# A change to a kernel

A Trainium2 kernel in raw Bass. Each change is traced through the code before it is run; then its result is given, and at the end why.

## The inputs

From the reference program:

~~~python
kernel_name = 'mk_gnn_resnorm_d2_gnn_r8_f32ec6'
~~~

The reference program's inputs, by name, type and shape:

~~~text
x: float32 [6250, 256]
src: int32 [106250]
dst: int32 [106250]
edge_weight1: float32 [106250, 1]
L0_gnn_mW1: float32 [513, 256]
L0_gnn_mb1: float32 [256]
L0_gnn_ln_g: float32 [256]
L0_gnn_ln_b: float32 [256]
L0_gnn_mW2: float32 [256, 256]
L0_gnn_mb2: float32 [256]
L0_gnn_uW1: float32 [512, 256]
L0_gnn_ub1: float32 [256]
L0_gnn_uW2: float32 [256, 256]
L0_gnn_ub2: float32 [256]
L1_gnn_W: float32 [256, 256]
L1_gnn_b: float32 [256]
~~~

## The kernel

This version passes the check below. Parts that the changes do not touch are left out, as marked.

~~~python
import concourse.bass as bass
from concourse import mybir
from contextlib import ExitStack
N = 6250
D = 256
E = 106250
P = 128
H = D // P
LN_EPS = 1e-5
QT = 4
TILES = -(-E // P)
CHUNKS = -(-TILES // P)
FULL = E // P
REST = E - FULL * P
NB = 125
BLOCKS = N // NB
QUADS = -(-(TILES + BLOCKS - 1) // QT)
VISITS = QUADS * QT
ROWS = N + NB
PAD = N
SUMROWS = 50 * P
TABLES = QT
PARTS = 3
CW = D + 1
ROUND = 1.5 * 2.0 ** 23
MAGIC = 0x5F3759DF
XSLOTS = 4
NEWTON = 3
NEWTON_OPS = 3 + 3 * NEWTON
TILE_QUADS = -(-TILES // QT)
RING = 64
# ... lines 32 to 36 left out
def gnn(nc, x, src, dst, edge_w, mW1, mb1, ln_g, ln_b, mW2, mb2, uW1, ub1, uW2, ub2, W, b, out):
# ... lines 38 to 41 left out
    p_tab = nc.dram_tensor("p_tab", (ROWS, D), f32, kind="Internal").ap()
    rec_tab = nc.dram_tensor("rec_tab", (CHUNKS * P * P, 3), f32, kind="Internal").ap()
    x1_tab = nc.dram_tensor("x1_tab", (ROWS, D), f32, kind="Internal").ap()
    loc_tab = nc.dram_tensor("loc_tab", (1, VISITS * P), bf16, kind="Internal").ap()
    wgt_tab = nc.dram_tensor("wgt_tab", (PARTS, VISITS * P), bf16, kind="Internal").ap()
    sums = [nc.dram_tensor(f"sum_{r}", (SUMROWS, D), f32, kind="Internal").ap() for r in range(TABLES)]
    with ExitStack() as ctx:
        def sb(name, shape, dt=f32):
            return ctx.enter_context(nc.sbuf_tensor(name, shape, dt))
        def sem(name):
            return ctx.enter_context(nc.semaphore(name))
        ident = sb("ident", [P, P])
# ... lines 54 to 59 left out
        b2r = sb("b2r", [P, D], bf16)
# ... lines 61 to 74 left out
        vloc = sb("vloc", [P, VISITS])
        vtab = sb("vtab", [P, VISITS], i32)
        vblk, vslot, tslot = (vtab[32 * i:32 * i + 1, :] for i in range(3))
        esrc = sb("esrc", [P, CHUNKS * P], i32)
        ekey = sb("ekey", [P, CHUNKS * P])
        ekeyh = sb("ekeyh", [P, 2, CHUNKS * P], bf16)
# ... lines 81 to 90 left out
        def cut(shape, dt=f32, parts=P):
            n = 1
            for m in shape:
                n *= m
            words = n if dt != bf16 else n // 2
            ap = arena[:, at_[0]:at_[0] + words]
            at_[0] += words
            assert at_[0] <= at_[1], at_
            ap = ap if dt == f32 else ap.bitcast(dt)
            names = "abcd"[:len(shape)]
            ap = ap.rearrange(f"p ({' '.join(names)}) -> p {' '.join(names)}", **dict(zip(names, shape)))
            return ap[0:parts]
# ... lines 103 to 105 left out
        msg = cut([2, QT, D])
        tot = cut([2, QT, D])
# ... lines 108 to 113 left out
        pick = cut([2, 2, VISITS])
        vdst = cut([VISITS])
        wrest = cut([2, VISITS])
        viota = cut([VISITS])
        viota_i = cut([VISITS]).bitcast(i32)
        VCH = -(-VISITS // P)
        locv = cut([VCH, P], bf16)
        wleft = cut([VCH, P])
        wvis = cut([PARTS, VCH, P], bf16)
# ... lines 123 to 125 left out
        pxin = cut([XSLOTS, D], parts=NB)
        prow = cut([2, D], parts=NB)
        qres = cut([2, D], parts=NB)
        w1cf = cut([2, D])
        w1cp = cut([PARTS, D], bf16)
        b2f = cut([3, D])
        b2p = cut([PARTS, D], bf16)
        zeros = cut([D])
        nextp = cut([P])
        wrap = cut([P])
        region(BIG_W + RING0_W, WORK_W)
        blk = cut([2, TABLES, D])
        half = cut([2, 2, D])
        agg = cut([2, D])
# ... lines 140 to 146 left out
        assert LATE + 3328 <= BIG_W + RING0_W
        u1 = cut([2 * H, D])
        u2 = cut([H, D])
        ub1b = cut([D])
        ub2b = cut([D])
        wl = cut([H, D])
        wt = cut([H, D])
        blb = cut([D])
        scr = sb("scr", [P, QT, P])
        key = sb("key", [P, 2, QT])
        keyh = sb("keyh", [P, 2, 2, QT], bf16)
        dup = sb("dup", [P, 2, QT])
        dif = sb("dif", [P, 2, QT, 2])
        sidx = sb("sidx", [P, 2, QT], i32)
        bst = sb("bst", [P, 2, QT, 6])
        mom = sb("mom", [P, 2, 5, QT])
        nwt = sb("nwt", [P, 2, 4, QT])
        tnum_i = sb("tnum_i", [P, CHUNKS], i32)
# ... lines 165 to 181 left out
        ps = ctx.enter_context(nc.psum_tensor("ps", [P, 8, 512], f32))
        PM, PZ, PP, PK = 0, 2, 4, 6
        def flat(ap):
            return ap.rearrange("p a b -> p (a b)")
# ... lines 186 to 191 left out
        s_const, s_constc, s_zeroed, s_pad = sem("s_const"), sem("s_constc"), sem("s_zeroed"), sem("s_pad")
        s_edges, s_weights, s_tables = sem("s_edges"), sem("s_weights"), sem("s_tables")
        s_ends, s_tile, s_prev, s_range = sem("s_ends"), sem("s_tile"), sem("s_prev"), sem("s_range")
        s_done_g, s_count, s_blk, s_pick, s_picked, s_visit = (sem("s_done_g"), sem("s_count"), sem("s_blk"),
                                                               sem("s_pick"), sem("s_picked"), sem("s_visit"))
        s_bias, s_wpart, s_wrow, s_wtr, s_wt = sem("s_bias"), sem("s_wpart"), sem("s_wrow"), sem("s_wtr"), sem("s_wt")
        s_xload = [sem(f"s_xload{i}") for i in range(XSLOTS)]
        s_xt, s_xtev, s_pqmm, s_prow, s_q1, s_qr, s_q2, s_q3 = (
            sem("s_xt"), sem("s_xtev"), sem("s_pqmm"), sem("s_prow"), sem("s_q1"), sem("s_qr"), sem("s_q2"), sem("s_q3"))
        s_pst = [sem("s_pst0"), sem("s_pst1")]
        s_turn_pool, s_turn_dve, s_turn_act = sem("s_turn_pool"), sem("s_turn_dve"), sem("s_turn_act")
        s_down, s_flag, f_ends, f_tile, f_prev, f_range = (sem("s_down"), sem("s_flag"), sem("f_ends"), sem("f_tile"),
                                                           sem("f_prev"), sem("f_range"))
        f_seq, f_count, f_based, f_ready, f_copied, f_done, f_load, f_back = (
            sem("f_seq"), sem("f_count"), sem("f_based"), sem("f_ready"), sem("f_copied"), sem("f_done"), sem("f_load"),
            sem("f_back"))
        s_xrows, s_x1st, s_out, s_ones = sem("s_xrows"), sem("s_x1st"), sem("s_out"), sem("s_ones")
        s_slots, s_esrct, s_esrc = sem("s_slots"), sem("s_esrct"), sem("s_esrc")
# ... lines 210 to 216 stand in the diff
                 "omm", "oadd", "res", "stat", "mom", "newt", "norm"]
        k = [{n: sem(f"b{l}_{n}") for n in BLOCK} for l in range(2)]
# ... lines 219 to 226 stand in the diff
            with eng.Fori(lo // by, hi // by) as it:
                for k_ in range(by):
                    step(it * by + k_, k_ % slots)
# ... lines 230 to 235 stand in the diff
                step(q, q % 4)
            with eng.Fori(1, hi // 4) as it:
                for k_ in range(4):
                    step(it * 4 + k_, k_)
            for q in range(hi, TILE_QUADS + 2):
                step(q, q % 4)
# ... lines 242 to 247 left out
        def inverse_root(dve, v, w, sem_, at, beside=lambda i: None):
            nc.vector.tensor_scalar(w[2].bitcast(i32), v.bitcast(i32), 1, None, ALU.logical_shift_right)\
                .then_inc(sem_, 1)
            nc.vector.tensor_scalar(w[1], v, -0.5, None, ALU.mult).then_inc(sem_, 1)
            beside(0)
            dve.wait_ge(sem_, at + 1)
            nc.vector.tensor_scalar(w[3].bitcast(i32), w[2].bitcast(i32), -1.0, float(MAGIC), ALU.mult, ALU.add)\
                .then_inc(sem_, 1)
            beside(1)
            for i in range(NEWTON):
                dve.wait_ge(sem_, at + 3 + 3 * i)
                nc.vector.tensor_tensor(w[2], w[3], w[3], ALU.mult).then_inc(sem_, 1)
                beside(2 + 3 * i)
                dve.wait_ge(sem_, at + 4 + 3 * i)
                nc.vector.tensor_tensor(w[0], w[2], w[1], ALU.mult).then_inc(sem_, 1)
                beside(3 + 3 * i)
                dve.wait_ge(sem_, at + 5 + 3 * i)
# ... lines 265 to 270 stand in the diff
        def tiles_down(eng):
            eng.wait_ge(s_flag, 1)
            return eng.value_load(down_i[0:1, 0:1], min_val=0, max_val=TILES)
        @block.sync
        def _(sp):
            sp.wait_ge(s_pad, 3)
            last, left = CHUNKS - 1, FULL - (CHUNKS - 1) * P
# ... lines 278 to 285 left out
            for dest, arr in ((w1, mW1[0:2 * D, :]), (w2, mW2)):
                sp.dma_start(dest[:, :, :], arr.rearrange("(k p) d -> p k d", p=P)).then_inc(s_weights, 16)
            for dest, row in ((w1cf[:, 0, :], mW1[2 * D:2 * D + 1, :]), (b1b[:, :], mb1), (b2f[:, 0, :], mb2)):
                row = row if len(row.shape) == 2 else row.rearrange("(a n) -> a n", a=1)
                sp.dma_start(dest, row.to_broadcast([P, D])).then_inc(s_weights, 16)
            for a, row in enumerate((ln_g, ln_b)):
# ... lines 292 to 303 stand in the diff
                             rec_tab.rearrange("(k r e) a -> r k (e a)", r=P, e=P)).then_inc(f_load, 16)
            def pq_step(q, k):
                n = q + XSLOTS - 1
                if live(n, BLOCKS):
                    if later(n, XSLOTS):
                        sp.wait_ge(s_xt, q)
                    for a, z in SPLIT:
                        sp.dma_start(pxin[a:z, (k - 1) % XSLOTS, :], x[bass.ds(n * NB + a, z - a), :])\
                            .then_inc(s_xload[(k - 1) % XSLOTS], 16)
                if live(q - 1, BLOCKS):
                    o = (k - 1) % 2
                    sp.wait_ge(s_prow, q)
# ... lines 316 to 322 stand in the diff
                    for v in range(2):
                        place_rows(v, v)
            def place_rows(v, par):
                if later(v, 2):
                    sp.wait_ge(e[0]["qexp"], 2 * (v - 1))
                sp.dma_start(lrow[0:NB, par, :], loc_tab[:, bass.ds(v * (QT * P), QT * P)].to_broadcast([NB, QT * P]))\
# ... lines 329 to 331 left out
            def store_places():
                sp.wait_ge(s_wvis, 5)
# ... lines 334 to 337 left out
                        .then_inc(s_vtab, 16)
                    sp.dma_start(row[whole * P:VISITS, :], held[0:VISITS - whole * P, whole, :]).then_inc(s_vtab, 16)
                sp.wait_ge(s_wpart, 5)
# ... lines 341 to 347 stand in the diff
            message_loop(sp, step_0)
            sp.wait_ge(e[0]["qexp"], 2 * QUADS)
            for g in range(BLOCKS // GROUP):
                for a, z in SPLIT:
                    sp.dma_start(rows[a:z, g * GROUP:(g + 1) * GROUP, 0:D], by_place(x, g)[a:z]).then_inc(s_xrows, 16)
            sp.wait_ge(e[0]["silu"], 2 * TILE_QUADS)
            for dest, arr in ((u1, uW1), (u2, uW2), (wl, W)):
# ... lines 355 to 361 stand in the diff
                for r in range(TABLES):
                    sp.dma_start(blk[:, par, r, :], sums[r][bass.ds(q * NB, P), :]).then_inc(k[0][f"load{par}"], 16)
            steps(sp, BLOCKS, 0, load_0)
# ... lines 365 to 367 left out
            for g in range(BLOCKS // GROUP):
                sp.wait_ge(k[0]["norm"], GROUP * (g + 1))
                store(g, x1_tab[0:N, :], s_x1st)
            sp.wait_ge(s_x1st, STORES)
            def load_1(q, par):
                if later(q, 2):
                    sp.wait_ge(k[1]["res"], q - 1)
                sp.dma_start(xin[:, par, :], x1_tab[bass.ds(q * NB, P), :]).then_inc(k[1][f"load{par}"], 16)
# ... lines 376 to 380 left out
            sp.wait_ge(s_out, STORES)
        @block.gpsimd
        def _(pool):
            nc.gpsimd.memset(loaded[:, 0:2, CHUNKS - 1, :].bitcast(i32), PAD).then_inc(s_pad, 2)
            nc.gpsimd.memset(loaded[:, 2, CHUNKS - 1, :], 0.0).then_inc(s_pad, 1)
# ... lines 386 to 405 left out
            nc.gpsimd.tensor_copy(identh[:, :], ident[:, :]).then_inc(s_const, 1)
# ... lines 407 to 411 left out
            with pool.If(tiles_down(pool) > 0):
                pool.wait_ge(f_ready, 5)
                def place(c):
# ... lines 415 to 418 left out
                    pool.sem_inc(s_turn_pool, 1)
                    pool.indirect_dma_start(
                        out=rec_tab[:, :], out_offset=bass.IndirectOffsetOnAxis(ap=f_slot_i[:, 0:1], axis=0),
                        in_=f_slot[:, :], in_offset=None).then_inc(f_done, 16)
                place(0)
                with pool.Fori(1, W_ALL) as c:
# ... lines 425 to 431 stand in the diff
            pool.wait_ge(s_esrc, 4)
            pool.wait_ge(s_bias, 6)
            pool.wait_ge(s_q3, BLOCKS)
            pool.wait_ge(s_wrow, 16)
            def gather_0(g):
                if g >= 4:
                    pool.wait_ge(e[0]["pre"], QT * (g - 3))
                if g >= RING_QUADS:
                    pool.wait_ge(e[0]["silu"], 2 * (g - RING_QUADS + 1))
                for u in range(QT):
                    tile = g * QT + u
                    pool.indirect_dma_start(
                        out=ring0[:, tile % RING, :], out_offset=None, in_=p_tab[:, :],
                        in_offset=bass.IndirectOffsetOnAxis(ap=esrc[:, tile:tile + 1], axis=0))\
                        .then_inc(e[0][f"gat{g % 4}"], 16)
# ... lines 447 to 462 stand in the diff
            def copy_x(q, par):
                if later(q, 2):
                    pool.wait_ge(k[0]["cols"], q - 1)
                    pool.sem_inc(s_turn_pool, 1)
                nc.gpsimd.tensor_copy(xin[0:NB, par, :], rows[0:NB, bass.ds(q, 1), 0:D]
                                      .rearrange("p a d -> p (a d)")).then_inc(k[0]["xcopy"], 1)
            steps(pool, BLOCKS, 0, copy_x)
            pool.wait_ge(s_x1st, STORES)
            pool.wait_ge(s_tables, 16 * (TABLES + 2))
            pool.wait_ge(s_esrc, 1)
            for tile in range(TILE_QUADS * QT):
                if tile >= RING - BEHIND:
                    pool.wait_ge(e[1]["agg"], tile - (RING - BEHIND) + 1)
                pool.indirect_dma_start(
                    out=ring[:, tile % RING, 0:D], out_offset=None, in_=x1_tab[:, :],
                    in_offset=bass.IndirectOffsetOnAxis(ap=esrc[:, tile:tile + 1], axis=0))\
                    .then_inc(s_ring[tile // QT % 4], 16)
            def add_bias(q, par):
                pool.wait_ge(s_mean, q + 1)
                if later(q, 2):
                    pool.wait_ge(k[1]["res"], q - 1)
                    pool.sem_inc(s_turn_pool, 1)
# ... lines 485 to 488 left out
            for q in range(4 * GROUP, 5 * GROUP):
                nc.gpsimd.tensor_scalar(rows[0:NB, q, 0:D], rows[0:NB, q, 0:D], momb[:, 1, q:q + 1],
                                        nwb[:, 3, q:q + 1], ALU.subtract, ALU.mult).then_inc(s_norm1["pool"], 1)
        @block.tensor
        def _(pe):
            pe.wait_ge(s_const, 10)
            pe.wait_ge(s_weights, 16 * 9)
# ... lines 496 to 520 left out
            pe.wait_ge(s_blk, 1)
            pe.wait_ge(s_edges, 16 * 9)
            for c in range(CHUNKS):
                pe.wait_ge(s_pick, 2 * (c + 1))
                for a in (1, 2):
                    edges = ends[:, 1, c, :] if a == 1 else loaded[:, 2, c, :]
                    for v in range(2):
                        last = nc.tensor.matmul(ps[:, 2 * a + v, 0:HV], edges, pick[:, c % 2, 0, v * HV:(v + 1) * HV],
                                                start=c == 0, stop=c == CHUNKS - 1)
                last.then_inc(s_picked, 1)
# ... lines 531 to 545 stand in the diff
                        pe.wait_ge(s_xtev, q - 1)
                    for h in range(H):
                        last = nc.tensor.transpose(ps[:, PZ + k % 2, h * P:h * P + NB],
                                                   pxin[:, k, h * P:(h + 1) * P], ident[0:NB, 0:NB])
                    last.then_inc(s_xt, 1)
                if live(q - 1, BLOCKS):
                    o = (k - 1) % 2
                    pe.wait_ge(s_xtev, q)
                    if later(q - 1, 2):
                        pe.wait_ge(s_qr, q - 2)
                    for h in range(H):
# ... lines 557 to 563 stand in the diff
                if later(q, 1):
                    pe.wait_ge(s["same"], q)
                for u in range(QT):
                    for i in range(2):
                        last = nc.tensor.matmul(ps[:, PK, u * P:(u + 1) * P],
# ... lines 569 to 571 left out
            def sum_same(q, par):
                pe.wait_ge(s["same"], q + 1)
                pe.wait_ge(s["msg"], q + 1)
# ... lines 575 to 577 left out
                last.then_inc(s["ded"], 1)
            def norm_columns(q, par):
                pe.wait_ge(s["norm"], q + 1)
                if later(q, 1):
                    pe.wait_ge(s["zev"], 2 * q)
                for h in range(H):
# ... lines 584 to 586 left out
                    last.then_inc(s["ztr"], 1)
# ... lines 588 to 684 left out
            def aggregate(q, k_):
                par = k_ % 2
                pe.load(slot_regs, vslot[:, bass.ds(q * QT, QT)])
                at = [pe.snap(reg, min_val=0, max_val=RING - 1) for reg in slot_regs]
# ... lines 689 to 733 left out
        def _(ac):
            def pq_step(q, par):
# ... lines 736 to 742 left out
                if live(q - 1, BLOCKS):
                    ac.wait_ge(s_prow, q)
                    ac.sem_inc(s_turn_act, 1)
                    nc.scalar.activation(big[0:NB, bass.ds(q - 1, 1), 0, :].rearrange("p a d -> p (a d)"),
                                         ps[0:NB, PM + 1 - par, D:2 * D], ACT.Copy).then_inc(s_q1, 1)
                if live(q - 2, BLOCKS):
                    ac.wait_ge(s_qr, q - 1)
                    ac.sem_inc(s_turn_act, 1)
# ... lines 751 to 756 stand in the diff
                ac.load([slot_reg], tslot[:, bass.ds(q, 1)])
                return ring0[:, bass.ds(ac.snap(slot_reg, min_val=0, max_val=RING - QT), QT), :]
            def silu(q, par, v, rows_):
                if v == 0:
                    ac.wait_ge(s["pre"], QT * (q + LAG) if not isinstance(q, int) else QT * min(q + LAG, QUADS))
                    if later(q, 2):
                        ac.wait_ge(s["ztr"], 2 * (q - 1))
                    ac.sem_inc(s_turn_act, 1)
                nc.scalar.activation(act[:, par, 2 * v:2 * v + 2, :], rows_[:, 2 * v:2 * v + 2, :], ACT.Silu)\
                    .then_inc(s["silu"], 1)
            def compare(q, par):
                ac.wait_ge(s["keyt"], q + 1)
                if later(q, 2):
                    ac.wait_ge(s["ded"], q - 1)
# ... lines 771 to 777 left out
            def norm_columns(q, par, h):
                ac.wait_ge(s["ztr"], 2 * q + h + 1)
                if h == 0 and later(q, 2):
                    ac.wait_ge(s["mm"], q - 1)
                nc.scalar.activation(zt[:, par, h, :], ps[:, PZ + h, :], ACT.Identity,
                                     bias=gb[:, h, 1:2], scale=gb[:, h, 0:1]).then_inc(s["zev"], 1)
            def message(q, par):
                ac.wait_ge(s["mm"], q + 1)
                if later(q, 2):
                    ac.wait_ge(s["ded"], q - 1)
                nc.scalar.activation(msg[:, par, :, 0:D],
                                     ps[:, PM:PM + 2, :].rearrange("p b (u d) -> p (b u) d", u=2), ACT.Silu)\
                    .then_inc(s["msg"], 1)
# ... lines 791 to 797 stand in the diff
            def step_0(q, k_):
                par = k_ % 2
                if live(q, TILE_QUADS):
                    rows_ = slots(q)
# ... lines 802 to 812 left out
            ac.wait_ge(s_weights, 16 * 9)
# ... lines 814 to 816 left out
            nc.scalar.activation(flat(wt[:, :, :]), ps[:, PK, :], ACT.Copy).then_inc(s_wt, 1)
# ... lines 818 to 841 left out
            def block_1(q, par):
# ... lines 843 to 849 left out
                if live(q - 1, BLOCKS):
# ... lines 851 to 854 left out
                    ac.sem_inc(s_turn_act, 1)
# ... lines 856 to 858 left out
            steps(ac, BLOCKS, 1, block_1, by=4)
            ac.wait_ge(s_shift, 2)
            for g in (2, 3):
                for q in range(g * GROUP, (g + 1) * GROUP):
                    nc.scalar.activation(rows[0:NB, q, 0:D], rows[0:NB, q, 0:D], ACT.Identity,
# ... lines 864 to 877 stand in the diff
            dve.wait_ge(s_const, 10)
            def find_ranges(sems_, at):
                ends_, tile, prev, range_ = sems_
# ... lines 881 to 883 left out
                nc.vector.tensor_scalar(thi[:, 0:2, :], thi[:, 0:2, :], 1.0 / NB, (NB - 1) / (2.0 * NB),
                                        ALU.mult, ALU.subtract).then_inc(tile, 1)
                dve.wait_ge(tile, 3)
                nc.vector.tensor_scalar(thi[:, 0:2, :], thi[:, 0:2, :], ROUND, None, ALU.add).then_inc(ends_, 1)
                dve.wait_ge(ends_, at + 1)
# ... lines 889 to 891 left out
                nc.vector.scalar_tensor_tensor(out=next_v[:, :], in0=thi[:, 3, :], scalar=1.0, in1=tnum[:, :],
                                               op0=ALU.add, op1=ALU.add).then_inc(range_, 1)
                dve.wait_ge(prev, 1)
                nc.vector.tensor_tensor(first_v[:, :], ps[:, PK, 0:CHUNKS], tnum[:, :], ALU.add).then_inc(range_, 1)
                dve.wait_ge(range_, 2)
            nc.vector.tensor_copy(viota[:, :], viota_i[:, :]).then_inc(s_ends, 1)
            find_ranges((s_ends, s_tile, s_prev, s_range), 2)
            nc.vector.tensor_tensor(down[:, 0:CHUNKS], ps[:, PK, 0:CHUNKS], thi[:, 2, :], ALU.is_gt).then_inc(s_down, 1)
# ... lines 900 to 904 left out
            with dve.If(tiles_down(dve) > 0):
# ... lines 906 to 920 left out
                def block_places(q):
# ... lines 922 to 931 left out
                    dve.sem_inc(f_count, 1)
# ... lines 933 to 943 left out
                dve.sem_inc(f_ready, 1)
                dve.wait_ge(f_load, 16)
                for a, whole in enumerate((ends[:, 0], ends[:, 1], loaded[:, 2])):
                    nc.vector.tensor_copy(whole.rearrange("p k e -> p (k e)"),
# ... lines 948 to 959 stand in the diff
                .then_inc(s_blk, 1)
            for c in range(CHUNKS):
                if c >= 2:
                    dve.wait_ge(s_picked, c - 1)
                nc.vector.tensor_scalar(pick[:, c % 2, 1, :], viota[:, :], next_v[:, c:c + 1], None, ALU.is_ge)\
                    .then_inc(s_pick, 1)
                dve.wait_ge(s_pick, 2 * c + 1)
# ... lines 967 to 1032 stand in the diff
                    if later(q, 2):
                        dve.wait_ge(s_pst[par], half_count(q - 2) * 32)
                        dve.wait_ge(s_q3, q - 1)
                    nc.vector.tensor_tensor(prow[:, par, :], ps[0:NB, PM + par, 0:D], b1b[0:NB, :], ALU.add)\
                        .then_inc(s_prow, 1)
                    dve.wait_ge(s_q1, q + 1)
                    nc.vector.tensor_tensor(qres[:, par, :], ps[0:NB, PM + par, D:2 * D],
                                            big[0:NB, bass.ds(q, 1), 0, :].rearrange("p a d -> p (a d)"),
                                            ALU.subtract).then_inc(s_qr, 1)
                if live(q - 1, BLOCKS):
                    o = 1 - par
                    dve.wait_ge(s_q2, q)
# ... lines 1045 to 1051 stand in the diff
                    dve.wait_ge(s["keyt"], q - 1)
                    dve.wait_ge(s["sidx"], q - 1)
                    dve.sem_inc(s_turn_dve, 1)
                nc.vector.tensor_copy(key[:, par, :], ekey[:, bass.ds(q * QT, QT)])
                nc.vector.tensor_copy(keyh[:, par, :, :], ekeyh[:, :, bass.ds(q * QT, QT)]).then_inc(s["keys"], 1)
            def one_hot(v, par):
                dve.wait_ge(s[f"loc{par}"], half_count(v) * 16)
                if later(v, 2):
                    dve.wait_ge(s["qexp"], 2 * (v - 1))
                    dve.sem_inc(s_turn_dve, 1)
# ... lines 1062 to 1077 left out
            def norm(q, par, beside):
                for u in range(QT):
# ... lines 1080 to 1082 left out
                    nc.vector.bn_stats(bst[:, par, u, :], act[:, par, u, :]).then_inc(s["bst"], 1)
                beside(2)
                dve.wait_ge(s["bst"], QT * (q + 1))
                m = mom[:, par]
                nc.vector.tensor_tensor(m[:, 0], bst[:, par, :, 1], bst[:, par, :, 4], ALU.subtract).then_inc(s["mom"], 1)
                nc.vector.tensor_tensor(m[:, 1], bst[:, par, :, 1], bst[:, par, :, 4], ALU.add).then_inc(s["mom"], 1)
                nc.vector.tensor_tensor(m[:, 2], bst[:, par, :, 2], bst[:, par, :, 5], ALU.add).then_inc(s["mom"], 1)
                dve.wait_ge(s["mom"], 7 * q + 1)
                nc.vector.scalar_tensor_tensor(out=m[:, 0], in0=m[:, 0], scalar=0.25, in1=m[:, 0],
                                               op0=ALU.mult, op1=ALU.mult).then_inc(s["mom"], 1)
                dve.wait_ge(s["mom"], 7 * q + 3)
                nc.vector.tensor_scalar(m[:, 2], m[:, 2], 1.0 / D, LN_EPS, ALU.mult, ALU.add).then_inc(s["mom"], 1)
                nc.vector.tensor_scalar(m[:, 4], m[:, 1], 0.5, None, ALU.mult).then_inc(s["mom"], 1)
                beside(3)
                dve.wait_ge(s["mom"], 7 * q + 6)
                nc.vector.tensor_tensor(m[:, 3], m[:, 2], m[:, 0], ALU.add).then_inc(s["mom"], 1)
                beside(4)
                dve.wait_ge(s["mom"], 7 * q + 7)
                inverse_root(dve, m[:, 3], [nwt[:, par, i] for i in range(4)], s["newt"], q * NEWTON_OPS,
                             lambda i: beside(i + 5))
                dve.wait_ge(s["newt"], (q + 1) * NEWTON_OPS)
                for u in range(QT):
                    last = nc.vector.tensor_scalar(act[:, par, u, :], act[:, par, u, :], m[:, 4, u:u + 1],
                                                   nwt[:, par, 3, u:u + 1], ALU.subtract, ALU.mult)
                last.then_inc(s["norm"], 1)
            def count_before(q, par, u):
                if u == 0:
                    dve.wait_ge(s["same"], q + 1)
                    if later(q, 1):
                        dve.wait_ge(s["dup"], QT * q)
                nc.vector.tensor_tensor_reduce(out=scr[:, u, :], in0=same[:, par, u, :], in1=lower[:, :],
                                               scale=1.0, scalar=0.0, op0=ALU.mult, op1=ALU.add,
                                               accum_out=dup[:, par, u:u + 1]).then_inc(s["dup"], 1)
            def sum_rows(q, par, part):
# ... lines 1117 to 1119 left out
                elif part == 1:
                    dve.wait_ge(s["dup"], QT * (q + 1))
                    dve.wait_ge(s["dif"], 2 * q + 1)
                    nc.vector.scalar_tensor_tensor(out=dif[:, par, :, 1], in0=dup[:, par, :], scalar=0.5,
                                                   in1=dif[:, par, :, 0], op0=ALU.is_gt, op1=ALU.mult)\
# ... lines 1125 to 1131 stand in the diff
            def step_0(q, k_):
                par = k_ % 2
                o = 1 - par
                def beside(i):
                    if live(q - 1, TILE_QUADS):
# ... lines 1137 to 1185 left out
                nc.vector.tensor_tensor(momb[:, 0], bstb[:, :, 1], bstb[:, :, 4], ALU.subtract).then_inc(t["mom"], 1)
                nc.vector.tensor_tensor(momb[:, 1], bstb[:, :, 1], bstb[:, :, 4], ALU.add).then_inc(t["mom"], 1)
                nc.vector.tensor_tensor(momb[:, 2], bstb[:, :, 2], bstb[:, :, 5], ALU.add).then_inc(t["mom"], 1)
# ... lines 1189 to 1191 left out
                nc.vector.tensor_scalar(momb[:, 1], momb[:, 1], 0.5, None, ALU.mult).then_inc(t["mom"], 1)
# ... lines 1193 to 1195 left out
                nc.vector.tensor_tensor(momb[:, 2], momb[:, 2], momb[:, 0], ALU.add).then_inc(t["mom"], 1)
# ... lines 1197 to 1288 left out
~~~

## The check

Each version is built for the chip and then run in the instruction-level simulator with its race detector on. The run must end, and the outputs must be finite and agree with the reference within bounds. A version can fail by a data race, a semaphore race, a deadlock, NaN or inf, wrong values, a read of memory that it has not written, or a refusal by the build. The simulator fills memory that was never written with NaN and refuses most reads of bytes that still belong to an earlier tile.

## Change 1, to the kernel above

~~~diff
--- before.py
+++ after.py
@@ -210,7 +210,7 @@
         s_vtr, s_wvis, s_vtab, s_late = sem("s_vtr"), sem("s_wvis"), sem("s_vtab"), sem("s_late")
         s_ring = [sem(f"s_ring{i}") for i in range(4)]
         EDGE = [["gat0", "gat1", "gat2", "gat3", "loc0", "loc1", "wgt0", "wgt1", "hott", "keyt", "apart", "same", "dup", "dif", "sidx", "qexp", "pre",
-                 "keys", "silu", "bst", "mom", "newt", "norm", "ztr", "zev", "mm", "msg", "ded", "tot", "added"],
+                 "keys", "silu", "bst", "mom", "newt", "norm", "ztr", "zev", "mm", "msg", "ded", "tot", "added0", "added1", "added2", "added3"],
                 ["hot", "agg", "acc"]]
         e = [{n: sem(f"e{l}_{n}") for n in EDGE[l]} for l in range(2)]
         BLOCK = ["load0", "load1", "xcopy", "half", "agg", "cnt", "cols", "colev", "hmm", "hpre", "hid", "hcols", "hcolev",
@@ -219,8 +219,8 @@
         s_mean, s_biased, s_shift = sem("s_mean"), sem("s_biased"), sem("s_shift")
         s_norm1 = {n: sem(f"s_norm1_{n}") for n in ("dve", "act", "pool")}
         block = ctx.enter_context(nc.Block())
-        def steps(eng, n, lag, step, ahead=0, by=2, slots=2):
-            lo = max(4, (lag + 3) // by * by)
+        def steps(eng, n, lag, step, ahead=0, by=2, slots=2, first=4):
+            lo = max(first, (lag + 3) // by * by)
             hi = (n - ahead) // by * by
             for q in range(-ahead, lo):
                 step(q, q % slots)
@@ -230,6 +230,7 @@
             for q in range(hi, n + lag):
                 step(q, q % slots)
         AHEAD = LAG + 2
+        PLACES_AT, WTR_AT = 28, 8
         def message_loop(eng, step):
             hi = (TILE_QUADS - LAG) // 4 * 4
             for q in range(-AHEAD, 4):
@@ -265,6 +266,9 @@
                 nc.vector.scalar_tensor_tensor(out=w[3], in0=w[0], scalar=1.5, in1=w[3], op0=ALU.add, op1=ALU.mult)\
                     .then_inc(sem_, 1)
                 beside(4 + 3 * i)
+        def zero_sums(eng, table):
+            eng.dma_start(table.rearrange("(p a) d -> p a d", p=P),
+                          zeros[:, :].unsqueeze(1).to_broadcast([P, SUMROWS // P, D])).then_inc(s_tables, 16)
         def visit_blocks(eng, q, regs):
             eng.load(regs, vblk[:, bass.ds(q * QT, QT)])
             return [eng.snap(reg, min_val=0, max_val=BLOCKS - 1) for reg in regs]
@@ -292,12 +296,12 @@
                 for h in range(H):
                     sp.dma_start(gb[:, h, a:a + 1], row[h * P:(h + 1) * P].rearrange("(p a) -> p a", a=1))\
                         .then_inc(s_weights, 16)
-            sp.wait_ge(s_zeroed, 1)
-            for t in sums:
-                sp.dma_start(t.rearrange("(p a) d -> p a d", p=P),
-                             zeros[:, :].unsqueeze(1).to_broadcast([P, SUMROWS // P, D])).then_inc(s_tables, 16)
-            for t in (p_tab, x1_tab):
-                sp.dma_start(t[N:ROWS, :], zeros[0:NB, :]).then_inc(s_tables, 16)
+            def zero_tables():
+                sp.wait_ge(s_zeroed, 1)
+                for t in (p_tab, x1_tab):
+                    sp.dma_start(t[N:ROWS, :], zeros[0:NB, :]).then_inc(s_tables, 16)
+                for t in sums[0:TABLES // 2]:
+                    zero_sums(sp, t)
             with sp.If(tiles_down(sp) > 0):
                 sp.wait_ge(f_done, 16 * W_ALL)
                 sp.dma_start(f_sorted.rearrange("p (k e) -> p k e", k=CHUNKS),
@@ -316,7 +320,9 @@
                     for a, z in SPLIT:
                         sp.dma_start(p_tab[bass.ds((q - 1) * NB + a, z - a), :], prow[a:z, o, :])\
                             .then_inc(s_pst[o], 16)
-                if isinstance(q, int) and q == 0:
+                if isinstance(q, int) and q == -1:
+                    zero_tables()
+                if isinstance(q, int) and q == PLACES_AT:
                     store_places()
                 if isinstance(q, int) and q == BLOCKS - 4:
                     sp.wait_ge(s_vtab, 16 * 2 * (1 + PARTS))
@@ -341,7 +347,7 @@
                 sp.dma_start(big[NB:P, :, :, :].rearrange("p j k d -> p j (k d)"),
                              w1cp[0:PARTS, :, :].rearrange("p k d -> p (k d)").unsqueeze(1)
                              .to_broadcast([PARTS, BLOCKS, PARTS * D])).then_inc(s_wrow, 16)
-            steps(sp, BLOCKS, 1, pq_step, ahead=XSLOTS - 1, by=XSLOTS, slots=XSLOTS)
+            steps(sp, BLOCKS, 1, pq_step, ahead=XSLOTS - 1, by=XSLOTS, slots=XSLOTS, first=32)
             def step_0(q, k_):
                 if live(q + LAG + 2, QUADS) and not (isinstance(q, int) and q + LAG < 0):
                     place_rows(q + LAG + 2, (k_ + LAG) % 2)
@@ -355,7 +361,8 @@
                 sp.dma_start(dest[:, :, :], arr.rearrange("(k p) d -> p k d", p=P)).then_inc(s_late, 16)
             for dest, row in ((ub1b, ub1), (ub2b, ub2), (blb, b)):
                 sp.dma_start(dest[:, :], row.rearrange("(a n) -> a n", a=1).to_broadcast([P, D])).then_inc(s_late, 16)
-            sp.wait_ge(e[0]["added"], 16 * QT * TILE_QUADS)
+            for u in range(QT):
+                sp.wait_ge(e[0][f"added{u}"], 16 * TILE_QUADS)
             def load_0(q, par):
                 if later(q, 2):
                     sp.wait_ge(k[0]["half"], q - 1)
@@ -425,7 +432,7 @@
                     pool.wait_ge(f_done, 16 * c)
                     pool.sem_inc(s_turn_pool, 1)
                     place(c)
-            pool.wait_ge(s_tables, 16 * (TABLES + 2))
+            pool.wait_ge(s_tables, 16 * 2)
             for par in (0, 1):
                 pool.wait_ge(s_pst[par], 32 * BLOCKS // 2)
             pool.wait_ge(s_vtab, 16 * 2 * (1 + PARTS))
@@ -447,16 +454,18 @@
             def add(q, par):
                 pool.wait_ge(e[0]["tot"], q + 1)
                 pool.wait_ge(e[0]["sidx"], q + 1)
-                if q >= 1:
-                    pool.wait_ge(e[0]["added"], q * (16 * QT))
                 for u in range(QT):
+                    if q >= 1:
+                        pool.wait_ge(e[0][f"added{u}"], q * 16)
                     pool.indirect_dma_start(
                         out=sums[u][:, :], in_=tot[:, par, u, :], in_offset=None,
                         out_offset=bass.IndirectOffsetOnAxis(ap=sidx[:, par, u:u + 1], axis=0),
-                        compute_op=ALU.add).then_inc(e[0]["added"], 16)
+                        compute_op=ALU.add).then_inc(e[0][f"added{u}"], 16)
             for q in range(-LAG - 1, TILE_QUADS + 2):
                 if q + LAG + 1 < TILE_QUADS:
                     gather_0(q + LAG + 1)
+                if q == 2:
+                    pool.wait_ge(s_tables, 16 * (TABLES + 2))
                 if q >= 2:
                     add(q - 2, q % 2)
             pool.wait_ge(s_xrows, STORES)
@@ -531,15 +540,19 @@
             for c in range(CHUNKS):
                 last = nc.tensor.transpose(ps[:, PK + c // 4, c % 4 * P:(c % 4 + 1) * P], ends[:, 0, c, :], ident[:, :])
             last.then_inc(s_esrct, 1)
-            for n, (rows_, bank) in enumerate(((vloc[:, :], PM), (wrest[:, 1, :], PP))):
-                pe.wait_ge(s_visit, (2, 5)[n])
+            def by_visit(rows_, bank):
                 for c in range(VCH):
                     m = min(P, VISITS - c * P)
                     last = nc.tensor.transpose(ps[0:m, bank + c // 4, c % 4 * P:(c % 4 + 1) * P],
                                                rows_[:, c * P:c * P + m], ident[:, :])
                 last.then_inc(s_vtr, 1)
-            pe.wait_ge(s_wvis, 1)
+            pe.wait_ge(s_visit, 2)
+            by_visit(vloc[:, :], PP)
             def pq_step(q, k):
+                if isinstance(q, int) and q == WTR_AT:
+                    pe.wait_ge(s_visit, 5)
+                    pe.wait_ge(s_esrc, 2)
+                    by_visit(wrest[:, 1, :], PK)
                 if live(q, BLOCKS):
                     pe.wait_ge(s_xload[k], (q // XSLOTS + 1) * 32)
                     if later(q, 2):
@@ -557,7 +570,7 @@
                         last = nc.tensor.matmul(ps[0:NB, PM + o, :], pcol[:, o, h, 0:NB], w1[:, h:2 * H:H, :],
                                                 start=h == 0, stop=h == H - 1)
                     last.then_inc(s_pqmm, 1)
-            steps(pe, BLOCKS, 1, pq_step, by=XSLOTS, slots=XSLOTS)
+            steps(pe, BLOCKS, 1, pq_step, by=XSLOTS, slots=XSLOTS, first=12)
             s = e[0]
             def keys(q, par):
                 pe.wait_ge(s["keys"], q + 1)
@@ -751,6 +764,8 @@
                     nc.scalar.activation(big[0:NB, bass.ds(q - 2, 1), 1, :].rearrange("p a d -> p (a d)"),
                                          qres[:, par, :], ACT.Copy).then_inc(s_q2, 1)
             steps(ac, BLOCKS, 2, pq_step, by=4)
+            for t in sums[TABLES // 2:TABLES]:
+                zero_sums(ac, t)
             s = e[0]
             slot_reg = ac.alloc_register("act_slot")
             def slots(q):
@@ -791,7 +806,9 @@
             def total(q, par):
                 ac.wait_ge(s["ded"], q + 1)
                 if later(q, 2):
-                    ac.wait_ge(s["added"], (q - 1) * (16 * QT))
+                    for u in range(QT):
+                        ac.wait_ge(s[f"added{u}"], (q - 1) * 16)
+                    ac.sem_inc(s_turn_act, 1)
                 nc.scalar.activation(tot[:, par, :, :],
                                      ps[:, PM:PM + 2, :].rearrange("p b (u d) -> p (b u) d", u=2), ACT.Copy)\
                     .then_inc(s["tot"], 1)
@@ -864,14 +881,6 @@
                                          bias=shiftb[:, q:q + 1], scale=nwb[:, 3, q:q + 1]).then_inc(s_norm1["act"], 1)
         @block.vector
         def _(dve):
-            def split(first, rest, parts, sem_, at):
-                left = [first, *rest]
-                nc.vector.tensor_copy(parts[0], first).then_inc(sem_, 1)
-                for i in range(PARTS - 1):
-                    dve.wait_ge(sem_, at + 2 * i + 1)
-                    nc.vector.tensor_tensor(left[i + 1], left[i], parts[i], ALU.subtract).then_inc(sem_, 1)
-                    dve.wait_ge(sem_, at + 2 * i + 2)
-                    nc.vector.tensor_copy(parts[i + 1], left[i + 1]).then_inc(sem_, 1)
             dve.wait_ge(s_edges, 16 * 9)
             nc.vector.tensor_copy(ends[:, :, :, :], loaded[:, 0:2].bitcast(i32)).then_inc(s_ends, 1)
             dve.wait_ge(s_ends, 1)
@@ -948,12 +957,38 @@
                                           f_sorted.rearrange("p (c a) -> p c a", a=3)[:, :, a]).then_inc(f_ends, 1)
                 dve.wait_ge(f_ends, 3)
                 find_ranges((f_ends, f_tile, f_prev, f_range), 3)
+            def split(first, rest, parts, sem_):
+                left = [first, *rest]
+                yield nc.vector.tensor_copy(parts[0], first).then_inc(sem_, 1)
+                for i in range(PARTS - 1):
+                    dve.wait_ge(sem_, 2 * i + 1)
+                    yield nc.vector.tensor_tensor(left[i + 1], left[i], parts[i], ALU.subtract).then_inc(sem_, 1)
+                    dve.wait_ge(sem_, 2 * i + 2)
+                    yield nc.vector.tensor_copy(parts[i + 1], left[i + 1]).then_inc(sem_, 1)
+            def weight_rows():
+                dve.wait_ge(s_weights, 16 * 9)
+                yield from split(w1cf[:, 0, :], [w1cf[:, 1, :], w1cf[:, 0, :]], [w1cp[:, i, :] for i in range(PARTS)],
+                                 s_wpart)
+                yield from split(b2f[:, 0, :], [b2f[:, 1, :], b2f[:, 2, :]], [b2p[:, i, :] for i in range(PARTS)],
+                                 s_bias)
+                dve.wait_ge(s_bias, 5)
+                yield nc.vector.tensor_scalar(b2f[:, 0, :], b2p[:, 0, :], ident[:, 0:1], None, ALU.mult)\
+                    .then_inc(s_range, 1)
+                dve.wait_ge(s_range, 3)
+                yield nc.vector.scalar_tensor_tensor(out=b2f[:, 1, :], in0=b2p[:, 1, :], scalar=ident[:, 1:2],
+                                                     in1=b2f[:, 0, :], op0=ALU.mult, op1=ALU.add).then_inc(s_range, 1)
+                dve.wait_ge(s_range, 4)
+                yield nc.vector.scalar_tensor_tensor(out=b2r[:, :], in0=b2p[:, 2, :], scalar=ident[:, 2:3],
+                                                     in1=b2f[:, 1, :], op0=ALU.mult, op1=ALU.add).then_inc(s_bias, 1)
+            weights_ = weight_rows()
             HV = VISITS // 2
             for c in range(CHUNKS):
                 if c >= 2:
                     dve.wait_ge(s_count, c - 1)
                 nc.vector.tensor_scalar(pick[:, c % 2, 0, :], viota[:, :], next_v[:, c:c + 1], None, ALU.is_ge)\
                     .then_inc(s_done_g, 1)
+                if c >= 1:
+                    next(weights_, None)
             dve.wait_ge(s_count, CHUNKS)
             nc.vector.tensor_tensor(vdst[:, :].rearrange("p (a v) -> p a v", a=2),
                                     viota[:, :].rearrange("p (a v) -> p a v", a=2), ps[:, 0:2, 0:HV], ALU.subtract)\
@@ -967,66 +1002,67 @@
                 nc.vector.scalar_tensor_tensor(out=pick[:, c % 2, 0, :], in0=viota[:, :], scalar=first_v[:, c:c + 1],
                                                in1=pick[:, c % 2, 1, :], op0=ALU.is_ge, op1=ALU.subtract)\
                     .then_inc(s_pick, 1)
-            dve.wait_ge(s_blk, 1)
-            nc.vector.tensor_copy(vblk[:, :], vdst[0:1, :]).then_inc(s_blk, 1)
-            dve.wait_ge(s_blk, 2)
-            nc.vector.tensor_tensor(viota[:, :], viota[:, :], vdst[:, :], ALU.subtract).then_inc(s_slots, 1)
-            dve.wait_ge(s_slots, 1)
-            nc.vector.tensor_scalar(wrest[:, 0, :], viota[:, :], 1.0 / RING, (RING - 1) / (2.0 * RING),
-                                    ALU.mult, ALU.subtract).then_inc(s_slots, 1)
-            dve.wait_ge(s_slots, 2)
-            nc.vector.tensor_scalar(wrest[:, 0, :], wrest[:, 0, :], ROUND, None, ALU.add).then_inc(s_slots, 1)
-            dve.wait_ge(s_slots, 3)
-            nc.vector.tensor_scalar(wrest[:, 0, :], wrest[:, 0, :], ROUND, None, ALU.subtract).then_inc(s_slots, 1)
-            dve.wait_ge(s_slots, 4)
-            nc.vector.scalar_tensor_tensor(out=vslot[:, :], in0=wrest[32:33, 0, :], scalar=float(-RING),
-                                           in1=viota[32:33, :], op0=ALU.mult, op1=ALU.add).then_inc(s_slots, 1)
-            dve.wait_ge(s_slots, 5)
-            dve.wait_ge(s_picked, CHUNKS)
+                if c >= 1:
+                    next(weights_, None)
+                    next(weights_, None)
             def picked(a):
                 return ps[:, 2 * a:2 * a + 2, 0:HV]
             def halves(ap):
                 return ap.rearrange("p (a v) -> p a v", a=2)
+            dve.wait_ge(s_blk, 1)
+            dve.wait_ge(s_picked, CHUNKS)
             nc.vector.scalar_tensor_tensor(out=halves(vloc[:, :]), in0=halves(vdst[:, :]), scalar=float(-NB),
                                            in1=picked(1), op0=ALU.mult, op1=ALU.add).then_inc(s_visit, 1)
             nc.vector.tensor_copy(halves(wrest[:, 0, :]), picked(2)).then_inc(s_visit, 1)
-            dve.wait_ge(s_visit, 2)
-            nc.vector.tensor_scalar(pick[:, 0, 0, :], vloc[:, :], 0.0, None, ALU.is_ge).then_inc(s_visit, 1)
-            dve.wait_ge(s_visit, 3)
-            nc.vector.scalar_tensor_tensor(out=pick[:, 0, 1, :], in0=vloc[:, :], scalar=float(NB), in1=pick[:, 0, 0, :],
-                                           op0=ALU.is_lt, op1=ALU.mult).then_inc(s_visit, 1)
-            dve.wait_ge(s_visit, 4)
-            nc.vector.tensor_tensor(wrest[:, 1, :], wrest[:, 0, :], pick[:, 0, 1, :], ALU.mult).then_inc(s_visit, 1)
-            dve.wait_ge(s_weights, 16 * 9)
-            dve.wait_ge(s_esrct, 1)
-            nc.vector.tensor_copy(esrc[:, :], flat(ps[:, PK:PK + 2, :])[:, 0:CHUNKS * P]).then_inc(s_esrc, 1)
-            nc.vector.tensor_copy(ekey[:, :], flat(ps[:, PK:PK + 2, :])[:, 0:CHUNKS * P]).then_inc(s_esrc, 1)
-            dve.wait_ge(s_esrc, 2)
-            nc.vector.tensor_copy(ekeyh[:, 0, :], ekey[:, :]).then_inc(s_esrc, 1)
-            dve.wait_ge(s_esrc, 3)
-            nc.vector.tensor_tensor(ekeyh[:, 1, :], ekey[:, :], ekeyh[:, 0, :], ALU.subtract).then_inc(s_esrc, 1)
+            for _ in weights_:
+                pass
             def by_visit(bank):
                 return flat(ps[:, bank:bank + 2, :])[:, 0:VCH * P].rearrange("p (c n) -> p c n", c=VCH)
-            dve.wait_ge(s_vtr, 1)
-            nc.vector.tensor_copy(locv[:, :, :], by_visit(PM)).then_inc(s_wvis, 1)
-            dve.wait_ge(s_vtr, 2)
-            nc.vector.tensor_copy(wvis[:, 0], by_visit(PP)).then_inc(s_wvis, 1)
-            dve.wait_ge(s_wvis, 2)
-            nc.vector.tensor_tensor(wleft[:, :, :], by_visit(PP), wvis[:, 0], ALU.subtract).then_inc(s_wvis, 1)
-            dve.wait_ge(s_wvis, 3)
-            nc.vector.tensor_copy(wvis[:, 1], wleft[:, :, :]).then_inc(s_wvis, 1)
-            dve.wait_ge(s_wvis, 4)
-            nc.vector.tensor_tensor(wvis[:, 2], wleft[:, :, :], wvis[:, 1], ALU.subtract).then_inc(s_wvis, 1)
-            split(w1cf[:, 0, :], [w1cf[:, 1, :], w1cf[:, 0, :]], [w1cp[:, i, :] for i in range(PARTS)], s_wpart, 0)
-            split(b2f[:, 0, :], [b2f[:, 1, :], b2f[:, 2, :]], [b2p[:, i, :] for i in range(PARTS)], s_bias, 0)
-            dve.wait_ge(s_bias, 5)
-            nc.vector.tensor_scalar(b2f[:, 0, :], b2p[:, 0, :], ident[:, 0:1], None, ALU.mult).then_inc(s_range, 1)
-            dve.wait_ge(s_range, 3)
-            nc.vector.scalar_tensor_tensor(out=b2f[:, 1, :], in0=b2p[:, 1, :], scalar=ident[:, 1:2], in1=b2f[:, 0, :],
-                                           op0=ALU.mult, op1=ALU.add).then_inc(s_range, 1)
-            dve.wait_ge(s_range, 4)
-            nc.vector.scalar_tensor_tensor(out=b2r[:, :], in0=b2p[:, 2, :], scalar=ident[:, 2:3], in1=b2f[:, 1, :],
-                                           op0=ALU.mult, op1=ALU.add).then_inc(s_bias, 1)
+            def visit_tables():
+                dve.wait_ge(s_visit, 2)
+                yield nc.vector.tensor_scalar(pick[:, 0, 0, :], vloc[:, :], 0.0, None, ALU.is_ge).then_inc(s_visit, 1)
+                dve.wait_ge(s_visit, 3)
+                yield nc.vector.scalar_tensor_tensor(out=pick[:, 0, 1, :], in0=vloc[:, :], scalar=float(NB),
+                                                     in1=pick[:, 0, 0, :], op0=ALU.is_lt, op1=ALU.mult)\
+                    .then_inc(s_visit, 1)
+                dve.wait_ge(s_visit, 4)
+                yield nc.vector.tensor_tensor(wrest[:, 1, :], wrest[:, 0, :], pick[:, 0, 1, :], ALU.mult)\
+                    .then_inc(s_visit, 1)
+                dve.wait_ge(s_esrct, 1)
+                yield nc.vector.tensor_copy(esrc[:, :], flat(ps[:, PK:PK + 2, :])[:, 0:CHUNKS * P]).then_inc(s_esrc, 1)
+                yield nc.vector.tensor_copy(ekey[:, :], flat(ps[:, PK:PK + 2, :])[:, 0:CHUNKS * P]).then_inc(s_esrc, 1)
+                dve.wait_ge(s_vtr, 1)
+                yield nc.vector.tensor_copy(locv[:, :, :], by_visit(PP)).then_inc(s_wvis, 1)
+                dve.wait_ge(s_esrc, 2)
+                yield nc.vector.tensor_copy(ekeyh[:, 0, :], ekey[:, :]).then_inc(s_esrc, 1)
+                dve.wait_ge(s_esrc, 3)
+                yield nc.vector.tensor_tensor(ekeyh[:, 1, :], ekey[:, :], ekeyh[:, 0, :], ALU.subtract)\
+                    .then_inc(s_esrc, 1)
+                dve.wait_ge(s_blk, 1)
+                yield nc.vector.tensor_copy(vblk[:, :], vdst[0:1, :]).then_inc(s_blk, 1)
+                dve.wait_ge(s_vtr, 2)
+                yield nc.vector.tensor_copy(wvis[:, 0], by_visit(PK)).then_inc(s_wvis, 1)
+                dve.wait_ge(s_wvis, 2)
+                yield nc.vector.tensor_tensor(wleft[:, :, :], by_visit(PK), wvis[:, 0], ALU.subtract).then_inc(s_wvis, 1)
+                dve.wait_ge(s_wvis, 3)
+                yield nc.vector.tensor_copy(wvis[:, 1], wleft[:, :, :]).then_inc(s_wvis, 1)
+                dve.wait_ge(s_wvis, 4)
+                yield nc.vector.tensor_tensor(wvis[:, 2], wleft[:, :, :], wvis[:, 1], ALU.subtract).then_inc(s_wvis, 1)
+                dve.wait_ge(s_blk, 2)
+                yield nc.vector.tensor_tensor(viota[:, :], viota[:, :], vdst[:, :], ALU.subtract).then_inc(s_slots, 1)
+                dve.wait_ge(s_slots, 1)
+                yield nc.vector.tensor_scalar(wrest[:, 0, :], viota[:, :], 1.0 / RING, (RING - 1) / (2.0 * RING),
+                                              ALU.mult, ALU.subtract).then_inc(s_slots, 1)
+                dve.wait_ge(s_slots, 2)
+                yield nc.vector.tensor_scalar(wrest[:, 0, :], wrest[:, 0, :], ROUND, None, ALU.add).then_inc(s_slots, 1)
+                dve.wait_ge(s_slots, 3)
+                yield nc.vector.tensor_scalar(wrest[:, 0, :], wrest[:, 0, :], ROUND, None, ALU.subtract)\
+                    .then_inc(s_slots, 1)
+                dve.wait_ge(s_slots, 4)
+                yield nc.vector.scalar_tensor_tensor(out=vslot[:, :], in0=wrest[32:33, 0, :], scalar=float(-RING),
+                                                     in1=viota[32:33, :], op0=ALU.mult, op1=ALU.add)\
+                    .then_inc(s_slots, 1)
+            visits_ = visit_tables()
             def pq_step(q, par):
                 if live(q, BLOCKS):
                     dve.wait_ge(s_pqmm, q + 1)
@@ -1045,7 +1081,11 @@
                     nc.vector.tensor_tensor(big[0:NB, bass.ds(q - 1, 1), 2, :].rearrange("p a d -> p (a d)"),
                                             qres[:, o, :], big[0:NB, bass.ds(q - 1, 1), 1, :]
                                             .rearrange("p a d -> p (a d)"), ALU.subtract).then_inc(s_q3, 1)
-            steps(dve, BLOCKS, 1, pq_step, by=4)
+                if isinstance(q, int):
+                    next(visits_, None)
+            steps(dve, BLOCKS, 1, pq_step, by=4, first=20)
+            assert next(visits_, None) is None
+            dve.wait_ge(s_slots, 5)
             s = e[0]
             def stage_keys(q, par):
                 if later(q, 2):
@@ -1125,7 +1165,9 @@
                         .then_inc(s["dif"], 1)
                 else:
                     if later(q, 2):
-                        dve.wait_ge(s["added"], (q - 1) * (16 * QT))
+                        for u in range(QT):
+                            dve.wait_ge(s[f"added{u}"], (q - 1) * 16)
+                        dve.sem_inc(s_turn_dve, 1)
                     dve.wait_ge(s["dif"], 2 * q + 2)
                     nc.vector.tensor_tensor(sidx[:, par, :], dif[:, par, :, 1], key[:, par, :], ALU.add)\
                         .then_inc(s["sidx"], 1)
~~~

### Trace

1. The hunks in order.
- Semaphores: `added` becomes `added0..3`.
- `steps` gains `first=4`. `PLACES_AT, WTR_AT = 28, 8` are new, and `zero_sums` is new: source `zeros`, +16 on `s_tables`.
- SP: the zeroing moves into `zero_tables()`, called at q = -1. It covers two pads, then sums[0:2]. `store_places` moves from q = 0 to q = 28, with `first=32`.
- SP `load_0` waits on four `added{u}`.
- Pool: the first `s_tables` wait drops from 96 to 32. The 96 wait moves to q == 2 of the message loop. `add` waits per table.
- PE: the vloc transposes go to PP (banks 4, 5). The wrest transposes go to PK (banks 6, 7) at q = 8. The `s_wvis` wait is dropped, with `first=12`.
- ACT: after its pq loop it issues the zeroing of sums[2:4]. `total` waits per table.
- DVE: `split` becomes a generator. `weight_rows` is interleaved with the pick loops, and `visit_tables` with the pq loop, `first=20`. `sum_rows` waits per table.

2. Constants: TILES = 831, CHUNKS = 7, BLOCKS = 50, QUADS = 220, VISITS = 880, VCH = 7, HV = 440, TILE_QUADS = 208.

3. Are `weight_rows` and `visit_tables` fully emitted? `weight_rows` yields 5 + 5 + 3 = 13. The first loop calls it 6 times and the second up to 12, and `for _ in weights_` drains any rest. `visit_tables` yields 18. DVE steps with integer q run q = 0..19 (lo = max(20, 4)), which is 20 calls, so vslot is emitted at q = 17 and the assert holds. `yield nc.vector...` issues before it suspends, so each wait precedes its own operation. Closed.

4. Are the special q values integers? SP: ahead 3, lo = 32, hi = 47 // 4 * 4 = 44, so -1 and 28 lie in the prologue and 46 in the tail. PE: lo = 12, so 8 is an integer. Closed.

5. Is there a cycle between PE and DVE? At q = 8 PE waits `s_visit` 5, which DVE emits in its q = 2 call, and `s_esrc` 2, emitted at q = 4. DVE at q = 4 needs `s_pqmm` 5, which PE gives at its step 5. DVE's q = 9 call waits `s_vtr` 2, given by PE at step 8, and DVE at q = 9 needs `s_pqmm` 10 anyway. `s_vtr` 1 is given before PE's loop, after `s_visit` 2, which DVE emits before its pq loop. SP at q = 28 waits `s_wvis` 5, emitted by DVE at q = 12; x blocks through n = 31 are already issued. No cycle.

6. PP reuse: picked(2) is `ps[:, 4:6]`, the same banks as PP. Its reader copies it into `wrest[:, 0]` and brings `s_visit` to 2. PE's `pe.wait_ge(s_visit, 2)` precedes `by_visit(vloc[:, :], PP)`. Closed. The PZ transposes reuse picked(1), whose reader raises `s_visit` to 1, so the same wait covers them. The PM matmuls follow the vdst read, covered by `pe.wait_ge(s_blk, 1)`.

7. PK reuse: the esrc and ekey copies read banks 6, 7 and raise `s_esrc` to 2, and `pe.wait_ge(s_esrc, 2)` precedes the second `by_visit`. The last chunk writes m = 880 - 768 = 112 partitions while DVE reads all 128. Partitions 112..127 of bank 7, columns 256..383, were written by the esrc transpose of chunk 6. In PP, bank 5 columns 0..439 were written by picked(2). No unwritten bytes. The next PK writer shown is PE `keys`, which waits `s["keys"]`, incremented by DVE after the loop. Closed.

8. SBUF reuse in `visit_tables`: `wrest[:, 0]` is rewritten at the 15th yield. Its reader is the 3rd yield (`s_visit` 5), which PE waits for before giving `s_vtr` 2, and DVE waits for that at the 10th yield. viota is rewritten at the 14th yield; its pick readers were consumed under `s_picked` 7. vblk raises `s_blk` to 2 before the viota change. Closed.

9. Per-table adds: one `added{u}` DMA is in flight at a time, because `pool.wait_ge(e[0][f"added{u}"], q * 16)` precedes the next. A wait for (q-1)*16 on ACT or DVE is therefore met only by the first q-1 adds. `add(0)` waits none, but the `s_tables` 96 wait at q == 2 precedes it. Closed.

10. ACT reads `zeros` with no `s_zeroed` wait. Is the memset ordered before? SP waits `s_zeroed` at q = -1 and issues x block 3 afterwards. PE waits that block's `s_xload`, and ACT's loop depends on PE and DVE progress through block 49. Ordered.

11. Is `zeros` overwritten while the sums are still being zeroed? Gathers into `ring0` now begin after only `s_tables` 32. The region lines that place `zeros` are left out, as is LAG, so this cannot be settled.

12. `s_tables` itself. It now receives +16 from each of six DMAs: p_tab pad, x1_tab pad, sums[0], sums[1] on SP, and sums[2], sums[3] on ACT, 96 in all. Before the change the one early wait was for all 96, so it could mean only that everything had landed. Now `pool.wait_ge(s_tables, 16 * 2)` is meant to mean that both pads landed. Does anything hold the other four back until the pads are in? SP issues in `zero_tables`: pad, pad, sums[0], sums[1], with no wait between. Up to 64 increments are in flight together.

13. Does issue order help? The Trainium skill's DMA page says completion is not FIFO per issuing engine, and that two DMAs in flight sharing one semaphore let a later one's engine completions fill the count of an earlier. A value of 32 can be 16 + 16 from pad and sums[0], or a mixture of early completions. The sums DMAs have a 128-partition outer dim. The pads have 125 rows (`t[N:ROWS, :]`, `zeros[0:NB, :]`), so by the same page they use a different k. Completion order is not fixed.

14. Does another wait order the pads or the ACT increments? Pool next waits `s_pst`, `s_vtab`, `s_esrc`, `s_bias`, `s_q3` and `s_wrow`; none is raised by a pad DMA. ACT's two DMAs follow its pq loop and wait for nothing on `s_tables` or from this Pool wait. Their increments are thus unordered with the pads and with the Pool wait. The gathers read p_tab, whose row PAD = 6250 lies in the pad (`loaded` is filled with PAD), so the wait carries a real dependency.

15. For comparison, the printed code elsewhere keeps such waits unambiguous: `s_weights` 16*9 is the total of nine DMAs, `s_pst` and `gat` are split by slot, and `added` is split into four by this very change. `s_tables` is the one semaphore left with a partial wait across several unordered DMAs.

16. Weighing: instruction schedules, banks and generator counts close. What stays open is the wait for 32 out of 96, which sums[0..1] on SP and sums[2..3] on ACT can meet in place of the pads. It stands on every schedule as a missing order and comes before any gather. The placement of `zeros` is a lesser, unseen risk. The expected first failure is a semaphore race on `s_tables` at Pool's first wait.

Verdict before the run: it fails with a semaphore race (chance of passing: 20 in 100).

### Result

The version failed with a semaphore race.

~~~text
SemaphoreRace: Pool (I-858) waits for semaphore $106 s_tables >= 32, which can be met by SP (I-94) (incremented it to 16), SP (I-95) (incremented it to 32) and also by SP (I-96) (incremented it to 48), SP (I-97) (incremented it to 64): on hardware the wait may pass after either.
~~~

## Trying a fix

Steps 12 to 14 found it: Pool I-858's `s_tables` wait for 32 should count pads I-94 and I-95, but sums I-96 and I-97 can fill it. An SP wait after the pads orders those sums, and ACT's through x block 3, behind both pads.

~~~diff
--- before.py
+++ after.py
@@ -301,4 +301,5 @@
                 for t in (p_tab, x1_tab):
                     sp.dma_start(t[N:ROWS, :], zeros[0:NB, :]).then_inc(s_tables, 16)
+                sp.wait_ge(s_tables, 16 * 2)
                 for t in sums[0:TABLES // 2]:
                     zero_sums(sp, t)
~~~

Both pad increments now precede every increment from the sums, so 32 identifies the pads, while the total stays 96. SP's new wait depends only on its two pad DMAs; x blocks 0 to 2 are already issued, so no cycle appears. The main risk is a hidden fault: `zeros` likely shares storage with `ring0`, and early gathers could overwrite it while sums are zeroed. That placement is left out, which keeps the chance well below certainty. Chance of passing: 74 in 100.

The patched version failed with a data race.

~~~text
RaceCondition: Single-core race (core 0)
WRITE(arena) without proper synchronization with prior op READ(arena) that updates s_tables to 96, but this WRITE only waited on s_tables >= 64. The prior op is SDMA packets on HWDGE queue of Activation (qActDynamicHW) engines 0,1,2,3,4,5,6,7,8,9,10,11,12,13,14,15 (#1 on engine 0).
Prior Instruction I-17708 : ACT DMACopy out=[dt.float32@sum_3_set:[[256, 6400], [1, 1], [1, 256]]] in=[dt.float32@arena_set+40176:[[45824, 128], [0, 50], [1, 256]]] queue=qActDynamicHW mode=Copy oob_is_err=True cce_op=AluOpType.bypass single_packet=False ant_dge_precooked=False  update:S[s_tables]+=16
Current Instruction I-17772 : ACT Activation wait:S[e0_mm]>=1 out=[dt.float32@arena_set+39680:[[45824, 128], [1, 1024]]] in=[dt.float32@ps_set:[[4096, 128], [1, 1024]], 0, 1, 0] func=ActivationFunctionType.Silu  update:S[e0_msg]++1
~~~

### A second try, on top of the first

The semaphore race is gone; a data race that it hid now shows. ACT DMACopy I-17708 writes `sum_3` while reading `zeros` at arena words 40176 to 40431 of each partition, and raises `s_tables` to 96. ACT activation I-17772 is `message` for quad 0: from 39680 it writes 1024 words, so they overlap `zeros`. Its wait is `e0_mm` >= 1, and its ordering reaches only `s_tables` >= 64. The change moved two table copies to ACT and reduced Pool's wait before the gathers from 96 to 32, removing the order between zeroing and messages. Pool's later 96 wait guards its adds, not the message write. ACT must see all six DMAs finish before overwriting their source. A full wait just after ACT issues its copies supplies this without reliance on unseen loop positions.

~~~diff
--- before.py
+++ after.py
@@ -768,4 +768,5 @@
             for t in sums[TABLES // 2:TABLES]:
                 zero_sums(ac, t)
+            ac.wait_ge(s_tables, 16 * (TABLES + 2))
             s = e[0]
             slot_reg = ac.alloc_register("act_slot")
~~~

The wait for 96 is the total of two pads and four sums, so no partial completion can satisfy it, and every read of `zeros` finishes before ACT reaches any message activation. The DMAs need nothing from ACT once issued, so the wait should not deadlock. Pool keeps its early gathers. A later fault may remain in the per-table adds or in unseen placements of other reused arena pieces, but the run already got through the first projection phase. Chance of passing: 80 in 100.

The patched version passed the check.

The run confirms both orders in the simulator; the patched version was not run on a chip. The waits cure both faults. SP gives up overlap by holding `sums[0:2]` and x block 3 behind the pads. ACT waits earlier than its first overlapping write needs. "ACT must see all six DMAs finish": an order through another engine would also do. The first try guessed, from left-out lines, that `zeros` shares storage with `ring0`; the run shows the overlap with `msg`.

## Why change 1 failed

The first rule comes from the Trainium skill's DMA page: DMAs in flight together on a shared semaphore need not complete in issue order. A partial wait identifies its DMAs only if every other increment is ordered after the wait or after the increments it counts. Before the change the wait was for the total, 96.

The second fault has another rule: a compute instruction may overwrite a DMA's source only after the DMA's reads are known to be done; its completion is one proof of that. The old full wait came before the gathers, and so before every message that writes over `zeros`.

Harm from the first fault on a chip is unclear. The wait alone proves nothing about the pads. Yet Pool also waits for `s_vtab` in full. Its 112-partition store is issued later by SP and probably uses 16 engines, and the page says such an increment lands after every earlier write from its engine. That may protect the pad rows, but the shape of `row` is left out.

The trace in hindsight. The forecast before the first run was right; steps 12 and 13 decided it.

Step 3 is false in "which is 20 calls": q = 48, 49 and 50 are integers too, so there are 23, and the 18 yields still end at q = 17.

Step 14 lists the `s_vtab` wait without applying the strong-ordering rule. The first message names only SP's increments, so ACT's part in that race stays unconfirmed. Step 15's "the one semaphore left" rests on left-out lines.

Step 11's doubt about `zeros` proved right in substance. The second run found it overwritten without an order behind the DMA's read, but by ACT's write to `msg`, where the step had named the gathers into `ring0`. Step 16's "a lesser, unseen risk" understated this: it was a second fault. The patched version closes it with ACT's full wait.

To carry over. When a wait on a semaphore shared by several DMAs is lowered from the total to a part, check whether the other DMAs on it can raise it before that wait passes; if so, order their increments behind the counted ones or behind the wait, or give the part its own semaphore. Check also what else the full wait protected, such as the DMAs' source buffer.
